# A change to a kernel

A Trainium2 kernel in raw Bass. Each change is traced through the code before it is run; then its result is given, and at the end why.

## The inputs

From the reference program:

~~~python
kernel_name = 'mk_flamingo_gated_d1_seqx_r4_7ec5dc'
~~~

The reference program's inputs, by name, type and shape:

~~~text
x: float32 [32, 112, 256]
ctx_512: float32 [32, 375, 128]
g_xattn: float32 [1]
g_ffn: float32 [1]
L0_xattn_Wq: float32 [256, 256]
L0_xattn_bq: float32 [256]
L0_xattn_Wk: float32 [128, 256]
L0_xattn_bk: float32 [256]
L0_xattn_Wv: float32 [128, 256]
L0_xattn_bv: float32 [256]
L0_xattn_Wo: float32 [256, 256]
L0_xattn_bo: float32 [256]
L0_ffn_Wg: float32 [256, 8]
L0_ffn_W1: float32 [8, 256, 1024]
L0_ffn_b1: float32 [8, 1024]
L0_ffn_W2: float32 [8, 1024, 256]
L0_ffn_b2: float32 [8, 256]
~~~

## The kernel

This version passes the check below. Parts that the changes do not touch are left out, as marked.

~~~python
import concourse.bass as bass
from concourse import mybir
from collections import namedtuple
from contextlib import ExitStack
F32 = mybir.dt.float32
F32R = mybir.dt.float32r
BF16 = mybir.dt.bfloat16
I32 = mybir.dt.int32
ALU = mybir.AluOpType
ACT = mybir.ActivationFunctionType
AXX = mybir.AxisListType.X
B, LQ, D = 32, 112, 256
LK, C = 375, 128
H, DK = 16, 16
NE, FF = 8, 1024
TOK = B * LQ
CAP = TOK * 2 // NE
NG = CAP // 128
# ... lines 19 to 25 left out
VW = 32
def wait(eng, sem, count):
    if not (isinstance(count, int) and count <= 0):
        eng.wait_ge(sem, count)
# ... lines 30 to 40 left out
def attention(nc, T, w, x, ctx_in, x1_out, xn_out):
    with ExitStack() as ctx:
        sem = Sems(nc, ctx, "a")
        def sb(name, shape, dt=F32):
            return ctx.enter_context(nc.sbuf_tensor("a_" + name, shape, dt))
        def banks(name, n=2):
            return [ctx.enter_context(nc.psum_tensor(f"a_{name}{i}", [128, 512], F32)) for i in range(n)]
# ... lines 48 to 65 left out
        V = [sb(f"V{i}", [128, 3, H, VW]) for i in range(2)]
# ... lines 67 to 69 left out
        O = sb("O", [128, 4 * LQ])
# ... lines 71 to 82 left out
        pT = banks("pT")
# ... lines 84 to 110 left out
        xt_ready, xt_copied, lg_ready, lg_copied = sem("xt_ready"), sem("xt_copied"), sem("lg_ready"), sem("lg_copied")
# ... lines 112 to 116 left out
        def live(b):
            return 0 <= b < B
# ... lines 119 to 140 left out
        def _(sp):
# ... lines 142 to 215 left out
        def _(act):
# ... lines 217 to 333 left out
        def _(dve):
# ... lines 335 to 397 left out
            def layernorm(b, k):
# ... lines 399 to 410 left out
                elif k % 3 == 1:
                    ins = dve.tensor_tensor(yy[:], y[:], y[:], ALU.mult)
                elif k % 3 == 2:
                    ins = dve.scalar_tensor_tensor(yy[:], yy[:], -0.5, var[:], ALU.mult, ALU.mult)
                else:
                    ins = dve.scalar_tensor_tensor(y[:], yy[:], 1.5, y[:], ALU.add, ALU.mult)
# ... lines 417 to 495 left out
        def _(pool):
# ... lines 497 to 510 left out
            for t, one in marks:
                pool.affine_select(out=t[:], in_=t[:], compare_op=ALU.not_equal, fill=one, base=0,
                                   pattern=[[-1, 128]], channel_multiplier=1).then_inc(ident_set, 1)
# ... lines 514 to 524 left out
        def _(pe):
            def x_transposes(g):
                wait(pe, xnt_copied, 2 * g)
                for k in range(2):
                    for b in range(4):
# ... lines 530 to 535 left out
                        last = pe.transpose(pT[k][:, b * LQ:(b + 1) * LQ], xin[g % 4][:, b, k * 128:(k + 1) * 128],
                                            T.ident[0:LQ, 0:LQ])
                    last.then_inc(xnt_ready, 1)
            def q_product(g, t):
                wait(pe, q_cut[t], 3 * g)
                for k in range(2):
                    pe.wait_ge(xnt_copied, 2 * g + k + 1)
                    last = pe.matmul(pQ[t][:, 0:4 * LQ], wq[:, k, t, :], xnT[:, k, :], start=(k == 0), stop=(k == 1))
# ... lines 544 to 548 left out
            def bank_free(m, pieces, u):
                at = [p[0] for p in pieces].index(u)
                for back in range(1, 6 * len(pieces)):
                    steps, k = divmod(at - back, len(pieces))
                    _, sem_, off, per, nth = pieces[k]
                    if live(m + steps + off):
                        pe.wait_ge(sem_, per * (m + steps + off) + nth)
                        return
            def scores_t(b, u):
# ... lines 558 to 562 left out
                wait(pe, exp_done, 12 * b + u - 1)
                for j in range(4):
                    h = 4 * quad + j
                    last = pe.matmul(pT[u % 2][:, j * LQ:(j + 1) * LQ], kst[b % 4][:, h, c * 128:(c + 1) * 128],
                                     q_of(b, slice(None), h), start=True, stop=True)
                last.then_inc(t_ready, 1)
            def scores_s(b, h):
                wait(pe, s_used, 16 * b + h - 1)
                pe.matmul(pS[h % 2][0:LQ, 0:LK], q_of(b, slice(0, ROWS), h), kst[b % 4][0:ROWS, h, 0:LK],
                          start=True, stop=True).then_inc(s_ready, 1)
            def weighted(b, quad):
                pe.wait_ge(exp_done, 12 * b + 3 * quad + 3)
                if quad == 0:
                    pe.wait_ge(v_copied, 2 * b + 2)
                    wait(pe, o_copied, b)
                for c in range(3):
                    n = KCH[c][1]
                    for j in range(4):
                        last = pe.matmul(pO[VW * j:VW * (j + 1), quad * LQ:(quad + 1) * LQ], V[b % 2][0:n, c, 4 * quad + j, :],
                                         P[(4 * b + quad) % 3][0:n, c, j * LQ:(j + 1) * LQ], start=(c == 0), stop=(c == 2),
                                         skip_group_check=True)
                if quad == 3:
                    last.then_inc(o_ready, 1)
            def keys(b, t, part):
# ... lines 587 to 589 left out
                else:
                    wait(pe, k_cut[0], 3 * b + (3 * t if b >= EARLY_K else 0))
                    wait(pe, k_cut[1], 3 * b)
# ... lines 593 to 602 left out
            def ct_transposes(b):
                pe.wait_ge(ctx_loaded[b % 2], 32 * (b // 2 + 1))
                for c, (k0, n) in enumerate(KCH):
                    last = pe.transpose(pM[1][:, k0:k0 + n], craw[b % 2][0:n, c, :], T.ident[0:n, 0:n])
                last.then_inc(ct_ready, 1)
# ... lines 608 to 611 left out
            def values(b, nth):
                if b == 0:
                    pe.wait_ge(wv_loaded, 16)
                for c in ((0, 1) if nth == 0 else (2,)):
                    k0, n = KCH[c]
                    last = pe.matmul(v_bank(b, nth)[0:n, c % 2 * D:(c % 2 + 1) * D], cT[b % 4][:, k0:k0 + n], wv[:],
                                     start=True, stop=True)
                last.then_inc(v_ready, 1)
# ... lines 620 to 622 left out
            for j in range(G):
# ... lines 624 to 662 left out
                if j < 4:
                    wait(pe, ct_copied, j)
# ... lines 665 to 668 left out
                if j == 0:
                    pe.wait_ge(bv_ready, 1)
                    pe.wait_ge(wo_loaded, 16)
                    for k in range(2):
                        last = pe.matmul(pK[0:LQ, 0:D], bv_wide[:, k, :], wo[:, k, :], start=(k == 0), stop=(k == 1))
                    last.then_inc(bo_ready, 1)
# ... lines 675 to 680 left out
            for m in range(FIRST, LAST):
# ... lines 682 to 688 left out
                for u in range(12):
# ... lines 690 to 693 left out
                    if u == 1 and live(m - 2):
# ... lines 695 to 698 left out
                        for k in range(2):
                            last = pe.matmul(pM[0][0:LQ, 0:NE], x2T[:, k * LQ:(k + 1) * LQ], wg[:, k, :], start=(k == 0),
                                             stop=(k == 1))
                        last.then_inc(lg_ready, 1)
                    if u == 1:
                        maxima_of(m + 2, 10)
                    if u == 6 and live(m):
                        bank_free(m, A_PIECES, 6)
                        pe.wait_ge(ot_used, m + 1)
                        for k in range(2):
                            last = pe.transpose(pM[0][:, k * LQ:(k + 1) * LQ], cc[m % 2][:, k * 128:(k + 1) * 128],
                                                T.ident[0:LQ, 0:LQ])
                        last.then_inc(cct_ready, 1)
# ... lines 712 to 715 left out
                    if u == 8 and live(m - 1):
                        bank_free(m, A_PIECES, 8)
                        pe.wait_ge(x2_ready, m)
                        for k in range(2):
                            last = pe.transpose(pM[0][:, k * LQ:(k + 1) * LQ], x2[(m - 1) % 2][:, k * 128:(k + 1) * 128],
                                                T.ident[0:LQ, 0:LQ])
                        last.then_inc(xt_ready, 1)
# ... lines 723 to 739 left out
                    if u == 3 and live(m):
                        bank_free(m, B_PIECES, 3)
                        pe.wait_ge(o_copied, m + 1)
                        for k in range(4):
                            last = pe.transpose(pM[1][0:LQ, k * 128:(k + 1) * 128], O[:, k * LQ:(k + 1) * LQ], T.ident[:])
                        last.then_inc(ot_ready, 1)
# ... lines 746 to 762 left out
                    if u == 9 and live(m):
                        bank_free(m, A_PIECES, 9)
                        pe.wait_ge(cct_copied, m + 1)
                        for k in range(2):
                            last = pe.matmul(pM[0][0:LQ, 0:D], ccT[:, k * LQ:(k + 1) * LQ], wo[:, k, :], start=(k == 0),
                                             stop=(k == 1))
                        last.then_inc(wo_ready, 1)
# ... lines 770 to 777 left out
def feed_forward_tiles(nc, T, ctx):
    def sb(name, shape, dt=F32):
        return ctx.enter_context(nc.sbuf_tensor(name, shape, dt))
    T.w1, T.w2 = sb("w1", [128, 2, FF]), sb("w2", [128, 8, D])
    T.w1h, T.w1l = ([sb(f"w1{p}{i}", [128, 2, FF], F32R) for i in range(2)] for p in "hl")
    T.w2hl = [sb(f"w2hl{i}", [128, 8, 2, D], F32R) for i in range(2)]
    T.w2h, T.w2l = ([w[:, :, q] for w in T.w2hl] for q in range(2))
    T.parts, T.place = sb("parts", [LQ, NE, 3, B], BF16), sb("place", [LQ, NE, 2, B])
    T.parts_e, T.place_e = sb("parts_e", [LQ, 3, B], BF16), sb("place_e", [LQ, 2, B])
    T.iota_b, T.iota_g, T.iota_p = sb("iota_b", [LQ, B]), sb("iota_g", [LQ, NG]), sb("iota_p", [LQ, 1])
    T.iota_l = sb("iota_l", [LQ, 128])
    T.hot, T.A = sb("hot", [LQ, B, NG], BF16), sb("A", [LQ, B, 5, NG], BF16)
    T.L = [sb(f"L{i}", [LQ, B // 4, 128], BF16) for i in range(4)]
    T.rt = sb("rt", [128, 5, NG])
    T.idx, T.gate = sb("idx", [128, NG], I32), sb("gate", [128, NG])
    sem = Sems(nc, ctx, "f")
    T.w_loaded, T.w_high, T.w_low = sem("w_loaded"), sem("w_high"), sem("w_low")
    T.listing, T.l_ready, T.l_used, T.idx_ready = sem("listing"), sem("l_ready"), sem("l_used"), sem("idx_ready")
    T.passed = sem("passed")
    T.spot, T.spot_i = sb("spot", [LQ, NE * B]), [sb(f"spot_i{i}", [LQ, NE * B], I32) for i in range(3)]
    T.spot_set, T.spots = sem("spot_set"), sem("spots")
LISTING = 11
def list_start(dve, T, at, expert):
    def link(k, ins):
        ins.then_inc(T.listing, 1)
        dve.wait_ge(T.listing, at(LISTING, k))
    wait(dve, T.l_used, at(4, 0))
# ... lines 805 to 809 left out
def list_hot(dve, T, at):
    def link(k, ins):
        ins.then_inc(T.listing, 1)
        dve.wait_ge(T.listing, at(LISTING, k))
# ... lines 814 to 817 left out
    dve.tensor_tensor(T.A[:, :, 1:4, :].rearrange("p b c g -> p c b g"), T.hot[:].unsqueeze(1).to_broadcast([LQ, 3, B, NG]),
                      T.parts_e[:].unsqueeze(3).to_broadcast([LQ, 3, B, NG]), ALU.mult).then_inc(T.listing, 1)
    dve.tensor_scalar(T.A[:, :, 4, :], T.hot[:], T.iota_p[:], None, ALU.mult).then_inc(T.listing, 1)
def all_places(dve, T):
    pi, hi_i, lo_i = T.spot_i
    dve.wait_ge(T.spot_set, 1)
    dve.tensor_scalar(pi[:].rearrange("p (c h) -> p h c", h=2), T.spot[:].rearrange("p (h c) -> p h c", h=2), -1.0, -1.0,
                      ALU.mult, ALU.add).then_inc(T.spots, 1)
# ... lines 826 to 829 left out
    for q, whole in enumerate((hi_i, lo_i)):
        dve.tensor_copy(T.place[:, :, q, :], whole[:].rearrange("p (e b) -> p e b", e=NE)).then_inc(T.spots, 1)
    dve.wait_ge(T.spots, 5)
def list_rows(dve, T, at, j):
    n = B // 4
    wait(dve, T.l_used, at(4, j - 3))
    dve.tensor_tensor(T.L[j][:], T.iota_l[:].unsqueeze(1).to_broadcast([LQ, n, 128]),
                      T.place_e[:, 1, j * n:(j + 1) * n].unsqueeze(2).to_broadcast([LQ, n, 128]), ALU.is_equal)\
       .then_inc(T.l_ready, 1)
def list_products(pe, T, at, pR, j, made=None):
# ... lines 840 to 842 left out
    for b in range(B // 4):
        k = j * (B // 4) + b
        last = pe.matmul(pR[:, 0:5 * NG], T.L[j][:, b, :], T.A[:, k].rearrange("p c g -> p (c g)"),
                         start=(k == 0), stop=(k == B - 1))
    last.then_inc(T.l_used, 1)
def list_end(dve, T, at, pR):
    def link(k, ins):
        ins.then_inc(T.listing, 1)
        dve.wait_ge(T.listing, at(LISTING, k))
    dve.wait_ge(T.l_used, at(4, 4))
    link(7, dve.tensor_copy(T.rt[:].rearrange("p c g -> p (c g)"), pR[:, 0:5 * NG]))
    wait(dve, T.idx_ready, at(2, 0))
    link(8, dve.scalar_tensor_tensor(T.idx[:], T.rt[:, 0, :], float(LQ), T.rt[:, 4, :], ALU.mult, ALU.add))
    link(9, dve.tensor_tensor(T.gate[:], T.rt[:, 1, :], T.rt[:, 2, :], ALU.add))
    link(10, dve.tensor_tensor(T.gate[:], T.gate[:], T.rt[:, 3, :], ALU.add))
    dve.tensor_scalar(T.gate[:], T.gate[:], T.gf[:], None, ALU.mult).then_inc(T.listing, 1)
def weights_high(act, T, p, at):
    act.wait_ge(T.w_loaded, at(32, 32))
    for k in range(4):
        src, h = ((T.w1, T.w1h[p]) if k < 2 else (T.w2, T.w2h[p]))
        part = (slice(None), k) if k < 2 else (slice(None), slice(4 * (k - 2), 4 * (k - 1)))
        act.activation(h[part], src[part], ACT.Copy).then_inc(T.w_high, 1)
def weights_low(eng, T, p, at, k):
    src, h, l = ((T.w1, T.w1h[p], T.w1l[p]) if k < 2 else (T.w2, T.w2h[p], T.w2l[p]))
    part = (slice(None), k) if k < 2 else (slice(None), slice(4 * (k - 2), 4 * (k - 1)))
    eng.wait_ge(T.w_high, at(4, k + 1))
    eng.tensor_tensor(l[part], src[part], h[part].bitcast(F32), ALU.subtract).then_inc(T.w_low, 1)
# ... lines 870 to 874 left out
def routing(nc, T, W1, W2):
    EB = NE * B
    with ExitStack() as ctx:
        sem = Sems(nc, ctx, "r")
        def sb(name, shape, dt=F32):
            return ctx.enter_context(nc.sbuf_tensor("r_" + name, shape, dt))
        def banks(name, n=2):
            return [ctx.enter_context(nc.psum_tensor(f"r_{name}{i}", [128, 512], F32)) for i in range(n)]
        en = sb("en", [LQ, EB])
        S = sb("S", [LQ, EB])
# ... lines 885 to 896 stand in the diff
        apart = sb("apart", [LQ, B // 4, 128])
# ... lines 898 to 904 stand in the diff
        parts_set, far, last_rows = sem("parts_set"), sem("far"), sem("last_rows")
# ... lines 906 to 913 stand in the diff
        def _(sp):
            load_weights(sp, T, W1, W2, slice(0, D), slice(0, FF))
            sp.wait_ge(T.w_loaded, 32)
        @block.gpsimd
        def _(pool):
            def then(ins):
                ins.then_inc(consts, 1)
                then.n += 1
                pool.wait_ge(consts, then.n)
            then.n = 0
# ... lines 924 to 929 stand in the diff
            then(pool.iota(T.iota_l[:], pattern=[[1, 128]], base=0, channel_multiplier=0, allow_small_or_imprecise_dtypes=True))
            then(pool.memset(ones[:], 1.0))
            then(pool.memset(same[:], 1.0))
            Q = B // 2
            blocks = same[:].rearrange("p (e q) -> p e q", q=Q)
            then(pool.affine_select(out=blocks, in_=blocks, compare_op=ALU.is_ge, fill=0.0, base=0,
                                    pattern=[[-Q, NE], [0, Q]], channel_multiplier=1))
            then(pool.affine_select(out=blocks, in_=blocks, compare_op=ALU.is_ge, fill=0.0, base=Q - 1,
                                    pattern=[[Q, NE], [0, Q]], channel_multiplier=-1))
            then(pool.affine_select(out=below[:], in_=same[:], compare_op=ALU.is_ge, fill=0.0, base=-1,
                                    pattern=[[1, 128]], channel_multiplier=-1))
            first, second, third = (T.parts[:, :, k, :] for k in range(3))
            s_of = S[:].rearrange("p (e b) -> p e b", e=NE)
            pool.wait_ge(v, 4)
            pool.tensor_copy(first, s_of).then_inc(parts_set, 1)
            pool.wait_ge(parts_set, 1)
            pool.tensor_tensor(s_of, s_of, first, ALU.subtract).then_inc(parts_set, 1)
# ... lines 947 to 949 left out
            pool.tensor_tensor(third, s_of, second, ALU.subtract).then_inc(parts_set, 1)
            pool.wait_ge(parts_set, 4)
            pool.tensor_copy(T.parts_e[:], T.parts[:, 0]).then_inc(T.listing, 1)
            for k in range(4):
                weights_low(pool, T, 0, at, k)
        @block.scalar
        def _(act):
# ... lines 957 to 964 stand in the diff
            for b in range(n):
                ins = act.activation(apart[:, b], T.iota_l[:], ACT.Abs, scale=-1.0, bias=T.place_e[:, 1, 3 * n + b:3 * n + b + 1])
            ins.then_inc(far, 1)
            act.wait_ge(far, 1)
            act.activation(T.L[3][:], apart[:], ACT.Relu, scale=-1.0, bias=ones[0:LQ, 0:1]).then_inc(last_rows, 1)
            act.activation(T.spot[:], pP[0:LQ, 0:EB], ACT.Copy).then_inc(T.spot_set, 1)
        @block.tensor
        def _(pe):
            pe.wait_ge(v, 4)
            for h in range(2):
                last = pe.transpose(pT[:, h * LQ:(h + 1) * LQ], Sr[:, h * 128:(h + 1) * 128], T.ident[0:LQ, 0:LQ])
            last.then_inc(pe_done, 1)
            pe.wait_ge(consts, 9)
            def total(k):
                pe.wait_ge(counted, k)
                pe.matmul(pC[:, 0:3], same[:], cnt[:], start=True, stop=True).then_inc(summed, 1)
            for k in range(ROUNDS):
                total(k + 1)
            pe.wait_ge(counted, ROUNDS + 1)
            pe.matmul(pC[:, 0:1], same[:], cnt[:, 0:1], start=True, stop=False)
            pe.matmul(pC[:, 0:1], below[:], ceq[:], start=False, stop=True).then_inc(summed, 1)
            pe.wait_ge(counted, ROUNDS + 2)
            pe.matmul(pC[:, 2:3], below[:], row[:], start=True, stop=True).then_inc(summed, 1)
            pe.wait_ge(counted, ROUNDS + 3)
            for h in range(2):
                last = pe.transpose(pP[0:LQ, h * 128:(h + 1) * 128], sel[:, h * LQ:(h + 1) * LQ], T.ident[:])
            last.then_inc(summed, 1)
# ... lines 992 to 996 left out
        def _(dve):
            n = [0]
            def link(ins):
                n[0] += 1
                ins.then_inc(v, 1)
                dve.wait_ge(v, n[0])
            link(dve.tensor_scalar(en[:].rearrange("p (e b) -> p e b", e=NE), T.lg[:].rearrange("p (b e) -> p e b", e=NE),
                                   -87.0, None, ALU.max))
            dve.wait_ge(act_done, 1)
            link(dve.tensor_scalar(en[:], en[:], 1.0, None, ALU.add))
            link(dve.reciprocal(S[:], en[:]))
            link(dve.tensor_scalar(Sr[:].rearrange("p (h c) -> p h c", h=2), S[:].rearrange("p (c h) -> p h c", h=2),
                                   2.0 ** 64, 2.0 ** -62, ALU.mult, ALU.max))
# ... lines 1010 to 1017 stand in the diff
                                            accum_out=cnt[:, j:j + 1])
# ... lines 1019 to 1025 stand in the diff
                dve.wait_ge(v, at + 2)
            for k in range(4):
                counts()
                best(k, n[0], k % 2)
# ... lines 1030 to 1062 stand in the diff
            dve.wait_ge(summed, ROUNDS + 1)
            dve.tensor_scalar(quota[:], pC[:, 0:1], float(CAP), 0.0, ALU.subtract, ALU.min).then_inc(v, 1)
            dve.tensor_tensor_scan(gts[:], ones[:], gt[:], 0.0, ALU.mult, ALU.add).then_inc(v, 1)
            dve.wait_ge(v, n[0])
            link(dve.scalar_tensor_tensor(cum[:], eqs[:], quota[:], gts[:], ALU.max, ALU.subtract))
            dve.tensor_copy(row[:], cum[:, 2 * LQ - 1:2 * LQ]).then_inc(counted, 1)
            link(dve.scalar_tensor_tensor(eq[:], eqs[:], quota[:], eq[:], ALU.is_ge, ALU.mult))
            link(dve.tensor_tensor(sel[:], eq[:], gt[:], ALU.add))
            dve.wait_ge(summed, ROUNDS + 2)
            link(dve.tensor_copy(quota[:], pC[:, 2:3]))
            dve.scalar_tensor_tensor(sel[:], cum[:], quota[:], sel[:], ALU.add, ALU.mult).then_inc(counted, 1)
            dve.wait_ge(summed, ROUNDS + 3)
            link(dve.tensor_scalar(pi[:].rearrange("p (c h) -> p h c", h=2),
                                   pP[0:LQ, 0:EB].rearrange("p (h c) -> p h c", h=2)[:, :, 0:B // 2], -1.0, -1.0, ALU.mult, ALU.add))
# ... lines 1077 to 1089 left out
def experts(nc, T, xn, W1, b1, W2, b2, out):
    CHUNK = [(0, 4), (4, NG)]
    with ExitStack() as ctx:
        sem = Sems(nc, ctx, "e")
        def sb(name, shape, dt=F32):
            return ctx.enter_context(nc.sbuf_tensor("e_" + name, shape, dt))
        def banks(name, n=2):
            return [ctx.enter_context(nc.psum_tensor(f"e_{name}{i}", [128, 512], F32)) for i in range(n)]
# ... lines 1098 to 1100 left out
        idx, gate = [sb(f"idx{i}", [128, NG], I32) for i in range(2)], [sb(f"gate{i}", [128, NG]) for i in range(2)]
        ex = sb("ex", [128, NG, D])
        exh, exl = sb("exh", [128, 2, CAP], F32R), sb("exl", [128, 2, CAP], F32R)
        hid = [sb(f"hid{i}", [128, 512]) for i in range(4)]
        hh, hl = sb("hh", [128, 8, CAP], F32R), sb("hl", [128, 8, CAP], F32R)
        y = [sb(f"y{i}", [128, D]) for i in range(NG)]
        p1, p2, pT, pR = banks("p1", 3), banks("p2"), banks("pT"), banks("pR", 1)[0]
        b1_loaded, b1_t, b1_c, b1_e = sem("b1_loaded"), sem("b1_t"), sem("b1_c"), sem("b1_e")
        b2_loaded = [sem("b2_loaded0"), sem("b2_loaded1")]
        gathered, added = [sem("gathered0"), sem("gathered1")], sem("added")
        xt_ready, xh_done, xl_done = sem("xt_ready"), sem("xh_done"), sem("xl_done")
# ... lines 1112 to 1114 left out
        def run(eng, step):
            def static(s):
                step(s // 2, s % 2, lambda off: 0 <= s + off < NE)
            static(-1)
            static(0)
            with eng.Fori(0, (NE - 4) // 2) as i:
                for r in (1, 2):
                    step(i, r, lambda off: True)
            for s in range(NE - 3, NE):
                static(s)
        def count(i, r, off, per, add):
            return i * (2 * per) + ((r + off) * per + add)
        def of(i, r, off):
            return lambda per, add: count(i, r, off, per, add)
        def fills(i, r, off, per, add=0):
            return i * per + ((r + off) // 2 * per + add)
        @block.sync
        def _(sp):
            sp.dma_start(b1raw[:], b1.rearrange("e (c p) -> (e c) p", p=128)).then_inc(b1_loaded, 16)
            def step(i, r, live):
                if live(0) and live(1):
                    wait_alone(sp, T.w_high, count(i, r, 0, 4, 4), passed)
                    wait_alone(sp, T.w_low, count(i, r, 0, 4, 4), passed)
                    if isinstance(i, int) and i == 0 and r == 0:
                        sp.wait_ge(gathered[0], 16 * 4)
                        sp.wait_ge(gathered[1], 16 * 3)
                    load_weights(sp, T, W1, W2, bass.ds(count(i, r, 1, D, 0), D), bass.ds(count(i, r, 1, FF, 0), FF))
                if live(1):
                    wait_alone(sp, y_read, count(i, r, -1, NG, NG), passed)
# ... lines 1144 to 1149 stand in the diff
                if live(1):
                    p = (r + 1) % 2
                    wait_alone(pool, y_done, count(i, r, -1, NG, NG), passed)
                    wait_alone(pool, added, count(i, r, -1, 16 * NG, 16 * NG), passed)
                    wait_alone(pool, T.listing, count(i, r, 1, LISTING, LISTING), passed)
                    pool.tensor_copy(idx[p][:], T.idx[:]).then_inc(T.idx_ready, 1)
                    pool.tensor_copy(gate[p][:], T.gate[:]).then_inc(T.idx_ready, 1)
                    wait_alone(pool, T.idx_ready, count(i, r, 1, 2, 2), passed)
                    wait_alone(pool, xt_ready, count(i, r, 0, 4, 4), passed)
                    for g in range(NG):
                        pool.indirect_dma_start(out=ex[:, g, :], out_offset=None, in_=xn,
                                                in_offset=bass.IndirectOffsetOnAxis(ap=idx[p][:, g:g + 1], axis=0))\
                            .then_inc(gathered[0 if g < CHUNK[0][1] else 1], 16)
                if live(0):
                    wait_alone(pool, added, count(i, r, -1, 16 * NG, 16 * NG), passed)
                    for g in range(NG):
                        wait_alone(pool, y_done, count(i, r, 0, NG, g + 1), passed)
# ... lines 1167 to 1179 stand in the diff
                    act.wait_ge(b1_e, count(i, r, 0, 1, 1))
                    for c, (g0, g1) in enumerate(CHUNK):
                        n = (g1 - g0) * 128
                        for f in range(8):
                            k = 8 * c + f
                            act.wait_ge(h_ready, count(i, r, 0, 16, k + 1))
                            wait(act, hl_done, count(i, r, 0, 16, k - 3))
# ... lines 1187 to 1201 stand in the diff
                    for g in range(3):
                        scaled(g)
                if live(1):
                    tokens_high(0)
# ... lines 1206 to 1212 stand in the diff
                    scaled(6)
            run(act, step)
        @block.vector
        def _(dve):
            def step(i, r, live):
                new = of(i, r, 2)
                first = isinstance(i, int) and i == 0 and r == 0
# ... lines 1220 to 1225 stand in the diff
                        for f in range(8):
                            k, cols = 8 * c + f, slice(g0 * 128, g1 * 128)
# ... lines 1228 to 1233 stand in the diff
                                if k == 12:
                                    list_end(dve, T, near, pR)
                            else:
                                if live(2) and k == 1:
                                    list_start(dve, T, new, at)
                                if live(2) and k in (4, 7, 10, 13):
                                    list_rows(dve, T, new, (k - 4) // 3)
                    dve.wait_ge(b2_loaded[r % 2], fills(i, r, 0, 16, 16))
                def result(g):
                    dve.wait_ge(y_ready, count(i, r, 0, NG, g + 1))
                    wait(dve, added, count(i, r, -1, 16 * NG, 16 * NG))
# ... lines 1245 to 1256 stand in the diff
                        if live(1):
                            weights_low(dve, T, (r + 1) % 2, of(i, r, 1), g)
                        if live(2) and g == 2 and not first:
                            list_end(dve, T, new, pR)
                        if g == 2 and first:
                            list_start(dve, T, new, at)
                if live(1):
                    tokens_low(0)
                if not live(0):
                    all_places(dve, T)
                    list_start(dve, T, new, at)
                if first:
                    list_rows(dve, T, new, 0)
                if live(0):
# ... lines 1271 to 1277 stand in the diff
                if live(0):
                    result(5)
                if first:
                    list_rows(dve, T, new, 3)
                if live(0):
                    result(6)
                if first:
                    list_end(dve, T, new, pR)
            run(dve, step)
        @block.tensor
        def _(pe):
            pe.wait_ge(b1_loaded, 16)
            pe.transpose(pT[0][:, 0:64], b1raw[:], T.ident[0:64, 0:64]).then_inc(b1_t, 1)
# ... lines 1291 to 1296 stand in the diff
                    for c, (g0, g1) in enumerate(CHUNK):
                        n, cols = (g1 - g0) * 128, slice(g0 * 128, g1 * 128)
                        pe.wait_ge(xl_done, count(i, r, 0, 4, 2 * c + 2))
                        for f in range(8):
                            if 8 * c + f >= 3:
                                pe.wait_ge(hh_done, count(i, r, 0, 16, 8 * c + f - 2))
                            fs, j = slice(f * 128, (f + 1) * 128), 0
                            for k in range(2):
                                for w, v in ((wh, exh), (wh, exl), (wl, exh)):
# ... lines 1306 to 1311 stand in the diff
                def second(g0, g1):
                    for g in range(g0, g1):
                        if g in (0, 4):
                            pe.wait_ge(hl_done, count(i, r, 0, 16, 8 if g == 0 else 16))
                        wait(pe, y_read, count(i, r, 0, NG, g - 1))
                        rows = slice(g * 128, (g + 1) * 128)
                        for f in range(8):
                            pe.matmul(p2[g % 2][:], hh[:, f, rows], T.w2hl[r % 2][:, f].rearrange("p q d -> p (q d)"),
                                      start=(f == 0), stop=(f == 7), skip_group_check=True)
                            last = pe.matmul(p2[g % 2][:, 0:D], hl[:, f, rows], T.w2h[r % 2][:, f, :], start=False,
                                             stop=(f == 7), skip_group_check=True)
                        last.then_inc(y_ready, 1)
                new = of(i, r, 2)
                if live(0):
                    second(0, 2)
                if live(0) and live(2) and not first:
                    for j in range(4):
# ... lines 1329 to 1347 stand in the diff
                    second(5, NG)
                if first:
                    for j in range(4):
                        list_products(pe, T, new, pR, j)
            run(pe, step)
def flamingo_gated_layer(nc, x, ctx_512, g_xattn, g_ffn, Wq, bq, Wk, bk, Wv, bv, Wo, bo, Wg, W1, b1, W2, b2, out):
    T = Tiles()
    x, out = x.rearrange("b p d -> (b p) d"), out.rearrange("b p d -> (b p) d")
    xn = nc.dram_tensor("xn_scratch", [TOK, D], F32, kind="Internal").ap()
    with ExitStack() as ctx:
        T.lg = ctx.enter_context(nc.sbuf_tensor("lg", [LQ, B * NE], F32))
        T.ident = ctx.enter_context(nc.sbuf_tensor("ident", [128, 128], F32))
        T.identb = ctx.enter_context(nc.sbuf_tensor("identb", [128, 128], BF16))
        T.gf = ctx.enter_context(nc.sbuf_tensor("gf", [128, 1], F32))
# ... lines 1362 to 1387 left out
~~~

## The check

Each version is built for the chip and then run in the instruction-level simulator with its race detector on. The run must end, and the outputs must be finite and agree with the reference within bounds. A version can fail by a data race, a semaphore race, a deadlock, NaN or inf, wrong values, a read of memory that it has not written, or a refusal by the build. The simulator fills memory that was never written with NaN and refuses most reads of bytes that still belong to an earlier tile.

## Change 1, to the kernel above

~~~diff
--- before.py
+++ after.py
@@ -885,12 +885,15 @@
         Sr = sb("Sr", [LQ, EB])
         ST = sb("ST", [128, 2 * LQ])
         junk = sb("junk", [128, 3, 2 * LQ], BF16)
-        tries = sb("tries", [128, 3])
+        held_tries = sb("tries", [128, 4])
+        tries = held_tries[:, 1:4]
         held = [sb(f"held{i}", [128, 4]) for i in range(2)]
         power = sb("power", [128, 1])
-        passing, low = [sb(f"passing{i}", [128, 1]) for i in range(2)], [sb(f"low{i}", [128, 1]) for i in range(2)]
+        passing, cand = sb("passing", [128, 1]), sb("cand", [128, 1])
         hits = sb("hits", [128, 3], BF16)
-        factors = sb("factors", [128, 5, 3])
+        FINE = 11
+        factors, spans = sb("factors", [128, 4, 3]), sb("spans", [128, FINE, 4])
+        units = sb("units", [128, FINE, 4])
         cnt, ceq, row = sb("cnt", [128, 3], BF16), sb("ceq", [128, 1], BF16), sb("row", [128, 1], BF16)
         quota = sb("quota", [128, 1])
         gt, eq, eqs, gts, cum, sel, ones = (sb(n, [128, 2 * LQ]) for n in ("gt", "eq", "eqs", "gts", "cum", "sel", "ones"))
@@ -898,7 +901,8 @@
         same, below = sb("same", [128, 128], BF16), sb("below", [128, 128], BF16)
         pi, hi_i, lo_i = (sb(n, [LQ, B], I32) for n in ("pi", "hi_i", "lo_i"))
         pF = banks("pF", 1)[0]
-        gaps, base = [pF[:, 16 + 4 * i:19 + 4 * i] for i in range(3)], sb("base", [128, 3])
+        spans_in, steps = pF[:, 16:16 + 4 * FINE], pF[:, 64:64 + 4 * FINE].rearrange("p (r j) -> p r j", j=4)
+        base = sb("base", [128, 4])
         pT, pC, pP, pR = banks("pT", 1)[0], banks("pC", 1)[0], banks("pP", 1)[0], banks("pR", 1)[0]
         v, pe_done, act_done, consts = sem("v"), sem("pe_done"), sem("act_done"), sem("consts")
         factors_set, factors_in = sem("factors_set"), sem("factors_in")
@@ -906,8 +910,8 @@
         counted, summed = sem("counted"), sem("summed")
         block = ctx.enter_context(nc.Block())
         FACTORS = [[2.0 ** 32, 2.0 ** 64, 2.0 ** 96], [2.0 ** 8, 2.0 ** 16, 2.0 ** 24], [4.0, 16.0, 64.0],
-                   [1.5, 2.0, 3.0], [0.125, 0.25, 0.375]]
-        ROUNDS = 4 + 11
+                   [1.5, 2.0, 3.0]]
+        ROUNDS = 4 + FINE
         def at(per, add):
             return add
         @block.sync
@@ -924,6 +928,11 @@
             for k, row_of in enumerate(FACTORS):
                 for j, f in enumerate(row_of):
                     pool.memset(factors[:, k, j:j + 1], f).then_inc(factors_set, 1)
+            for r in range(FINE):
+                pool.memset(units[:, r], 2.0 ** (-3 - 2 * r)).then_inc(factors_set, 1)
+            pool.iota(spans[:], pattern=[[0, FINE], [1, 4]], base=0, channel_multiplier=0, allow_small_or_imprecise_dtypes=True)                .then_inc(factors_set, 1)
+            pool.wait_ge(factors_set, 13 + FINE)
+            pool.tensor_tensor(spans[:], spans[:], units[:], ALU.mult).then_inc(factors_set, 1)
             then(pool.iota(T.iota_b[:], pattern=[[1, B]], base=0, channel_multiplier=0, allow_small_or_imprecise_dtypes=True))
             then(pool.iota(T.iota_g[:], pattern=[[1, NG]], base=0, channel_multiplier=0, allow_small_or_imprecise_dtypes=True))
             then(pool.iota(T.iota_p[:], pattern=[[0, 1]], base=0, channel_multiplier=1, allow_small_or_imprecise_dtypes=True))
@@ -957,8 +966,9 @@
             act.wait_ge(v, 1)
             act.activation(en[:].rearrange("p (e b) -> p e b", e=NE), en[:].rearrange("p (e b) -> p e b", e=NE), ACT.Exp, scale=-1.0)\
                .then_inc(act_done, 1)
-            act.wait_ge(factors_set, 15)
-            act.activation(pF[:, 0:15], factors[:].rearrange("p a b -> p (a b)"), ACT.Copy).then_inc(factors_in, 1)
+            act.wait_ge(factors_set, 14 + FINE)
+            act.activation(pF[:, 0:12], factors[:].rearrange("p a b -> p (a b)"), ACT.Copy).then_inc(factors_in, 1)
+            act.activation(spans_in, spans[:].rearrange("p r j -> p (r j)"), ACT.Copy).then_inc(factors_in, 1)
             weights_high(act, T, 0, at)
             act.wait_ge(T.listing, 2)
             n = B // 4
@@ -1010,8 +1020,8 @@
             dve.wait_ge(pe_done, 1)
             link(dve.tensor_copy(ST[:], pT[:, 0:2 * LQ]))
             link(dve.memset(held[0][:, 3:4], 2.0 ** -62))
-            dve.wait_ge(factors_in, 1)
-            link(dve.tensor_scalar(tries[:], pF[:, 0:3], held[0][:, 3:4], None, ALU.mult))
+            dve.wait_ge(factors_in, 2)
+            link(dve.tensor_scalar(tries, pF[:, 0:3], held[0][:, 3:4], None, ALU.mult))
             def counts():
                 for j in range(3):
                     ins = dve.tensor_scalar(junk[:, j], ST[:], tries[:, j:j + 1], None, ALU.is_ge, ALU.add,
@@ -1019,7 +1029,7 @@
                 ins.then_inc(counted, 1)
             def best(k, at, r):
                 dve.wait_ge(summed, k + 1)
-                dve.scalar_tensor_tensor(held[r][:, 0:3], pC[:, 0:3], float(CAP), tries[:], ALU.is_ge, ALU.mult)\
+                dve.scalar_tensor_tensor(held[r][:, 0:3], pC[:, 0:3], float(CAP), tries, ALU.is_ge, ALU.mult)\
                    .then_inc(v, 1)
                 dve.wait_ge(v, at + 1)
                 dve.tensor_reduce(held[1 - r][:, 3:4], held[r][:], mybir.AxisListType.X, ALU.max).then_inc(v, 1)
@@ -1030,33 +1040,24 @@
                 n[0] += 2
                 now = held[1 - k % 2][:, 3:4]
                 if k < 3:
-                    link(dve.tensor_scalar(tries[:], pF[:, 3 * k + 3:3 * k + 6], now, None, ALU.mult))
+                    link(dve.tensor_scalar(tries, pF[:, 3 * k + 3:3 * k + 6], now, None, ALU.mult))
             link(dve.tensor_scalar(power[:].bitcast(I32), now.bitcast(I32), 0x7F800000, None, ALU.bitwise_and))
-            link(dve.tensor_scalar(gaps[0], pF[:, 12:15], power[:], None, ALU.mult))
-            link(dve.tensor_scalar(tries[:], gaps[0], now, None, ALU.add))
-            def step_of(r):
-                return gaps[r % 3][:, 0:1]
-            def raised(r, old):
-                return dve.scalar_tensor_tensor(low[r % 2][:], step_of(r), passing[r % 2][:], old, ALU.mult, ALU.add)
-            for r in range(ROUNDS - 4):
+            link(dve.tensor_scalar(steps, spans_in.rearrange("p (r j) -> p r j", j=4), power[:], None, ALU.mult))
+            link(dve.tensor_scalar(held_tries[:], steps[:, 0], now, None, ALU.add))
+            for r in range(FINE):
+                final = r == FINE - 1
                 counts()
-                if r > 0:
-                    n[0] += 1
-                    raised(r - 1, now).then_inc(v, 1)
-                    now = low[(r - 1) % 2][:]
-                if r < ROUNDS - 5:
-                    link(dve.tensor_scalar(gaps[(r + 1) % 3], gaps[r % 3], 0.25, None, ALU.mult))
-                    link(dve.tensor_scalar(base[:], gaps[(r + 1) % 3], now, None, ALU.add))
-                dve.wait_ge(v, n[0])
+                if not final:
+                    link(dve.tensor_scalar(base[:], steps[:, r + 1], held_tries[:, 0:1], None, ALU.add))
                 dve.wait_ge(summed, r + 5)
-                link(dve.tensor_scalar(hits[:], pC[:, 0:3], float(CAP), None, ALU.is_ge, ALU.add, accum_out=passing[r % 2][:]))
-                if r < ROUNDS - 5:
-                    link(dve.scalar_tensor_tensor(tries[:], step_of(r).to_broadcast([128, 3]), passing[r % 2][:], base[:], ALU.mult,
+                link(dve.tensor_scalar(hits[:], pC[:, 0:3], float(CAP), None, ALU.is_ge, ALU.add, accum_out=passing[:]))
+                if final:
+                    link(dve.scalar_tensor_tensor(cand[:], steps[:, r, 1:2], passing[:], held_tries[:, 0:1], ALU.mult, ALU.add))
+                else:
+                    link(dve.scalar_tensor_tensor(held_tries[:], steps[:, r, 1:2].to_broadcast([128, 4]), passing[:], base[:], ALU.mult,
                                                   ALU.add))
-            link(raised(ROUNDS - 5, now))
-            cand = low[(ROUNDS - 5) % 2][:]
-            dve.tensor_scalar(gt[:], ST[:], cand, None, ALU.is_gt, ALU.add, accum_out=cnt[:, 0:1])
-            dve.tensor_scalar(eq[:], ST[:], cand, None, ALU.is_equal, ALU.add, accum_out=ceq[:]).then_inc(counted, 1)
+            dve.tensor_scalar(gt[:], ST[:], cand[:], None, ALU.is_gt, ALU.add, accum_out=cnt[:, 0:1])
+            dve.tensor_scalar(eq[:], ST[:], cand[:], None, ALU.is_equal, ALU.add, accum_out=ceq[:]).then_inc(counted, 1)
             dve.wait_ge(counted, ROUNDS + 1)
             n[0] += 3
             dve.tensor_tensor_scan(eqs[:], ones[:], eq[:], 0.0, ALU.mult, ALU.subtract).then_inc(v, 1)
@@ -1144,6 +1145,7 @@
                     sp.dma_start(b2s[(r + 1) % 2][:], b2[bass.ds(count(i, r, 1, 1, 0), 1)].rearrange("a d -> (a d)")
                                  .partition_broadcast(128)).then_inc(b2_loaded[(r + 1) % 2], 16)
             run(sp, step)
+            sp.wait_ge(added, NE * NG * 16)
         @block.gpsimd
         def _(pool):
             def step(i, r, live):
@@ -1167,13 +1169,19 @@
                         pool.indirect_dma_start(out=out, out_offset=bass.IndirectOffsetOnAxis(ap=idx[r % 2][:, g:g + 1], axis=0),
                                                 in_=y[g][:], in_offset=None, compute_op=ALU.add).then_inc(added, 16)
             run(pool, step)
-            pool.wait_ge(added, NE * NG * 16)
         @block.scalar
         def _(act):
             act.wait_ge(b1_t, 1)
             act.activation(b1s[:], pT[0][:, 0:64], ACT.Copy).then_inc(b1_c, 1)
             act.wait_ge(b1_c, 1)
             def step(i, r, live):
+                first = isinstance(i, int) and i == 0 and r == 0
+                def tokens_high(c, off=1):
+                    g0, g1 = CHUNK[c]
+                    for kk in range(2):
+                        act.wait_ge(xt_ready, count(i, r, off, 4, 2 * c + kk + 1))
+                        act.activation(exh[:, kk, g0 * 128:g1 * 128], pT[kk][:, 0:(g1 - g0) * 128], ACT.Copy)\
+                           .then_inc(xh_done, 1)
                 if live(0):
                     b1e = b1s_of[r % 2]
                     act.activation(b1e[:], b1s[:, bass.ds(count(i, r, 0, 8, 0), 8)], ACT.Copy).then_inc(b1_e, 1)
@@ -1187,15 +1195,11 @@
                             act.activation(hid[k % 4][:, 0:n], p1[k % 3][:, 0:n], ACT.Gelu, bias=b1e[:, f:f + 1])
                             act.activation(hh[:, f, g0 * 128:g1 * 128], p1[k % 3][:, 0:n], ACT.Gelu, bias=b1e[:, f:f + 1])\
                                .then_inc(hh_done, 1)
+                            if first and k == 1:
+                                tokens_high(1, 0)
                 def scaled(g):
                     act.wait_ge(y_read, count(i, r, 0, NG, g + 1))
                     act.activation(y[g][:], y[g][:], ACT.Copy, scale=gate[r % 2][:, g:g + 1]).then_inc(y_done, 1)
-                def tokens_high(c):
-                    g0, g1 = CHUNK[c]
-                    for kk in range(2):
-                        act.wait_ge(xt_ready, count(i, r, 1, 4, 2 * c + kk + 1))
-                        act.activation(exh[:, kk, g0 * 128:g1 * 128], pT[kk][:, 0:(g1 - g0) * 128], ACT.Copy)\
-                           .then_inc(xh_done, 1)
                 if live(0) and live(1):
                     weights_high(act, T, (r + 1) % 2, of(i, r, 1))
                 if live(0):
@@ -1206,7 +1210,7 @@
                 if live(0):
                     scaled(3)
                     scaled(4)
-                if live(1):
+                if live(0) and live(1):
                     tokens_high(1)
                 if live(0):
                     scaled(5)
@@ -1220,6 +1224,12 @@
                 near = of(i, r, 1)
                 def at(per):
                     return count(i, r, 2, per, 0)
+                def tokens_low(c, off=1):
+                    g0, g1 = CHUNK[c]
+                    for kk in range(2):
+                        dve.wait_ge(xh_done, count(i, r, off, 4, 2 * c + kk + 1))
+                        dve.tensor_tensor(exl[:, kk, g0 * 128:g1 * 128], pT[kk][:, 0:(g1 - g0) * 128],
+                                          exh[:, kk, g0 * 128:g1 * 128].bitcast(F32), ALU.subtract).then_inc(xl_done, 1)
                 if live(0):
                     for c, (g0, g1) in enumerate(CHUNK):
                         n = (g1 - g0) * 128
@@ -1228,6 +1238,8 @@
                             dve.wait_ge(hh_done, count(i, r, 0, 16, k + 1))
                             dve.tensor_tensor(hl[:, f, cols], hid[k % 4][:, 0:n], hh[:, f, cols].bitcast(F32),
                                               ALU.subtract).then_inc(hl_done, 1)
+                            if first and k == 1:
+                                tokens_low(1, 0)
                             if first:
                                 if k in (1, 3, 5, 7):
                                     list_rows(dve, T, near, (k - 1) // 2)
@@ -1245,12 +1257,6 @@
                     dve.tensor_tensor(y[g][:], p2[g % 2][:, 0:D], b2s[r % 2][:], ALU.add).then_inc(y_half, 1)
                     dve.wait_ge(y_half, count(i, r, 0, NG, g + 1))
                     dve.tensor_tensor(y[g][:], p2[g % 2][:, D:2 * D], y[g][:], ALU.add).then_inc(y_read, 1)
-                def tokens_low(c):
-                    g0, g1 = CHUNK[c]
-                    for kk in range(2):
-                        dve.wait_ge(xh_done, count(i, r, 1, 4, 2 * c + kk + 1))
-                        dve.tensor_tensor(exl[:, kk, g0 * 128:g1 * 128], pT[kk][:, 0:(g1 - g0) * 128],
-                                          exh[:, kk, g0 * 128:g1 * 128].bitcast(F32), ALU.subtract).then_inc(xl_done, 1)
                 if live(0):
                     for g in range(4):
                         result(g)
@@ -1271,7 +1277,7 @@
                     result(4)
                 if first:
                     list_rows(dve, T, new, 1)
-                if live(1):
+                if live(0) and live(1):
                     tokens_low(1)
                 if first:
                     list_rows(dve, T, new, 2)
@@ -1291,6 +1297,16 @@
             pe.wait_ge(b1_c, 1)
             def step(i, r, live):
                 first = isinstance(i, int) and i == 0 and r == 0
+                def transposes(c, off=1):
+                    for kk in range(2):
+                        wait(pe, xl_done, count(i, r, off, 4, 2 * c + kk - 1))
+                        for g in range(*CHUNK[c]):
+                            last = pe.transpose(pT[kk][:, (g - CHUNK[c][0]) * 128:(g - CHUNK[c][0] + 1) * 128],
+                                                ex[:, g, kk * 128:(kk + 1) * 128], T.ident[:])
+                        last.then_inc(xt_ready, 1)
+                def keep_clock(n):
+                    for _ in range(n):
+                        pe.matmul(p1[2][:], T.w1h[0][:, 0, 0:128], T.w1h[0][:, 0, 0:512], start=True, stop=True)
                 if live(0):
                     wh, wl = T.w1h[r % 2], T.w1l[r % 2]
                     pe.wait_ge(T.w_low, count(i, r, 0, 4, 4))
@@ -1306,6 +1322,9 @@
                                     last = pe.matmul(p1[(8 * c + f) % 3][:, 0:n], w[:, k, fs], v[:, k, cols], start=(j == 0), stop=(j == 5))
                                     j += 1
                             last.then_inc(h_ready, 1)
+                            if first and 8 * c + f == 1:
+                                pe.wait_ge(gathered[1], 16 * 3)
+                                transposes(1, 0)
                             if first and 8 * c + f == 10:
                                 for j in range(4):
                                     list_products(pe, T, of(i, r, 1), pR, j)
@@ -1329,19 +1348,17 @@
                         list_products(pe, T, new, pR, j)
                 if live(0):
                     second(2, 4)
-                def transposes(c):
-                    for kk in range(2):
-                        wait(pe, xl_done, count(i, r, 1, 4, 2 * c + kk - 1))
-                        for g in range(*CHUNK[c]):
-                            last = pe.transpose(pT[kk][:, (g - CHUNK[c][0]) * 128:(g - CHUNK[c][0] + 1) * 128],
-                                                ex[:, g, kk * 128:(kk + 1) * 128], T.ident[:])
-                        last.then_inc(xt_ready, 1)
+                if not live(0):
+                    pe.wait_ge(T.w_high, 4)
+                    keep_clock(15)
                 if live(1):
                     pe.wait_ge(gathered[0], count(i, r, 1, 16 * 4, 16 * 4))
                     transposes(0)
+                if not live(0):
+                    keep_clock(6)
                 if live(0):
                     second(4, 5)
-                if live(1):
+                if live(0) and live(1):
                     pe.wait_ge(gathered[1], count(i, r, 1, 16 * 3, 16 * 3))
                     transposes(1)
                 if live(0):
~~~

### Trace

1. The hunks, in order.
- Buffers: `held_tries` [128,4] with `tries` as columns 1:4; single `passing` and `cand`; `factors` drops to [128,4,3]; new `spans` and `units` [128,11,4].
- PSUM bank `pF`: factors in 0:12, `spans_in` in 16:60, `steps` in 64:108; `base` grows to four columns.
- `FACTORS` loses a row; `ROUNDS` = 4 + 11 = 15, as before.
- Pool fills `units` and `spans` and counts on `factors_set`.
- ACT makes two copies into `pF`, `factors_in` reaching 2.
- DVE: new wait, new fine search.
- SP takes over the last `added` wait from Pool.
- ACT, DVE and PE in `experts`: the second chunk of expert 0 moves from step -1 into step 0 after k == 1.
- PE: `keep_clock` matmuls on `p1[2]` in step -1.

2. `factors_set`. Twelve factor memsets, eleven unit memsets and one iota make 24. `pool.wait_ge(factors_set, 13 + FINE)` asks for 24, so the product sees finished inputs; this wait matters because the Trainium skill's GPSIMD page says consecutive Pool instructions are no barrier between its cores. The product brings 25, and `act.wait_ge(factors_set, 14 + FINE)` asks for 25. The only incrementer is Pool, and each wait asks for the full total at its point, so no mixture of increments can meet it early.

3. `pF`. Do the ranges collide or does a bank conflict arise? The ranges 0:12, 16:60 and 64:108 are disjoint within 512 columns. ACT writes twice; DVE first reads after `dve.wait_ge(factors_in, 2)`. From there DVE alone touches the bank, while PE writes `pC`, a different tensor and bank. `steps` is fp32, legal for a DVE write into PSUM. Its instruction has one PSUM tensor input; `power` is a pointer scalar.

4. Values of the fine search. `spans[r][j]` = j * 2^(-3-2r), so `steps[:, 0]` is power times 0, 0.125, 0.25, 0.375. The removed row was 0.125, 0.25, 0.375, and each removed round multiplied by 0.25; `2.0 ** (-3 - 2 * r)` does the same. `held_tries` becomes now, now+s, now+2s, now+3s, so column 0 carries the old `low`.
- r = 0: `counts()` uses columns 1:4; `base` = `steps[:, 1]` + column 0; PE's sum gives `summed` 5; `passing` is p in 0..3; the new `held_tries` is s0*p + now + j*s1. Column 0 is now + s0*p, which is what `raised` used to compute.
- r = 5: the same form, with `steps[:, 6]` existing.
- r = 10: `final` skips `base`, so index 11 is never formed; `cand` = s10*p + column 0, s10 being power * 2^-23.
The values agree with the old search.

5. Orders in the fine search. Is `held_tries` rewritten while `counts()` reads it? The rewrite follows `dve.wait_ge(summed, r + 5)`, which needs `counted` r + 5, raised by the last count. Is any value read stale on DVE, where the skill warns that a same-engine read needs a wait? `power`, `steps`, `held_tries`, `base`, `passing` and `cand` are each written under `link`, which waits on `v` at once. The dropped `dve.wait_ge(v, n[0])` served an unlinked `raised`, which is gone, so `n[0]` stays equal to the increments. The later `n[0] += 3` matches the same three raw increments. A single `passing` is safe, since its reader is linked before the next round writes it.

6. Coverage of new memory. `held_tries[:, 0:1]` is unwritten through the coarse rounds, where only columns 1:4 are used; its first read is in `base`, after the full write `held_tries[:]`. The final `scalar_tensor_tensor` takes in0 from PSUM and in1 from SBUF, so at most one tensor input is in PSUM. `hits` and the `pC` reads are unchanged.

7. The end of `experts`. `sp.wait_ge(added, NE * NG * 16)` is 896, the total of 56 scatters; only the full total meets it. Pool may finish its stream earlier, but SP stays in the block until the data lands.

8. Step -1 after the change (i = -1, r = 1). PE waits `T.w_high` 4, which ACT raised in `routing` through `weights_high(act, T, 0, at)`. `keep_clock(15)` reads `w1h[0]`, column block 0, written by k = 0 there; the next `weights_high` writes `w1h[1]`. Output is [128,512] fp32, one bank, start and stop both true. Does any reader see it? ACT reads `p1[k % 3]` for k = 2 only after `h_ready` 3, and PE's k = 2 group starts with `start=(j == 0)`, on the same in-order PE. The junk is overwritten.
Then `gathered[0]`: -128 + 128 + 64 = 64, and `transposes(0)` brings `xt_ready` to 2. ACT and DVE follow with `tokens_high(0)` and `tokens_low(0)`, giving `xh_done` 2 and `xl_done` 2.

9. Step 0. Could the moved work deadlock? PE waits `xl_done` 2 for c = 0, met in step 8. It issues f = 0 and 1 with no `hh_done` wait, raising `h_ready` to 2, then waits `gathered[1]` 48. Pool issued all seven gathers in step -1, where its `xt_ready` target is -8 + 4 + 4 = 0. `transposes(1, 0)` waits `xl_done` 1 and 2, both met, and brings `xt_ready` to 4.
ACT at k = 0, 1 has `hl_done` targets -3 and -2, then waits `xt_ready` 3 and 4. DVE finishes k = 0, 1 after `hh_done` 2 and waits `xh_done` 3 and 4. None of these waits points back to a later k. PE's f = 3 wants `hh_done` 1, and c = 1 wants `xl_done` 4, which `tokens_low(1, 0)` gives.

10. Races around the move. `pT[0]` is overwritten after `xl_done` 1, and DVE's read itself followed ACT's through `xh_done`; the same holds for `pT[1]`. ACT and DVE therefore never share a bank at once. `exh` and `exl` columns 512:896 are written while PE reads 0:512. Could Pool refill `ex` for expert 1 too early? Its gathers sit behind `wait_alone(pool, xt_ready, count(i, r, 0, 4, 4), passed)`, which is 4 in step 0, now reached only after the moved transposes. Hence `gathered[1]` also cannot hold next-expert increments at the 48 wait.

11. Later trips. In step 0, `transposes(0)` for expert 1 waits `xl_done` 3 and 4, and chunk 1 waits `gathered[1]` 96 and `xl_done` 5 and 6; `xt_ready` goes to 8. In step 1 through the loop, `first` is false and `live` is always true, so the old path remains. Step 7 has `live(1)` false and skips all transposes. Totals are four per expert everywhere, each chunk being done exactly once. Names hold as well: `first` is defined ahead of each use on ACT, DVE and PE, and the helpers' `g0, g1` are local.

12. Weighing. The riskiest new access is PE's rewrite of `pT`, with reads of `ex`, in the middle of expert 0. It is closed by `wait(pe, xl_done, count(i, r, off, 4, 2 * c + kk - 1))` and Pool's `xt_ready` 4. No fault was found in the search, the counts or the operands. Left-out lines, such as block ends and `wait_alone`, keep some doubt. The forecast is a pass.

Verdict before the run: it passes the check (chance of passing: 88 in 100).

### Result

The version passed the check. It also gave the right result on a Trainium2 chip.

## Why change 1 passed

A near version failed with a data race:

~~~text
PsumBankConflict: PSUM bank conflict (core 0): DVE READ(r_pF0) and the earlier Activation WRITE(r_pF0) both use PSUM bank 0, partitions 0-31, and nothing orders them: the earlier instruction is Activation instruction #920 and engine DVE is only synchronized with Activation instructions through #919.
Prior Instruction I-12304 : ACT Activation wait:S[r_factors_set]>=56 out=[dt.float32@r_pF0_set+16:[[512, 128], [1, 44]]] in=[dt.float32@r_spans_set:[[44, 128], [1, 44]], 0, 1, 0] func=ActivationFunctionType.Copy  update:S[r_factors_in]++1
[cut]
~~~

From that version to this one (the hunks that bear on the fault; 2 others are left out):

~~~diff
--- before.py
+++ after.py
@@ -964,8 +967,7 @@
             act.activation(en[:].rearrange("p (e b) -> p e b", e=NE), en[:].rearrange("p (e b) -> p e b", e=NE), ACT.Exp, scale=-1.0)\
                .then_inc(act_done, 1)
-            act.wait_ge(factors_set, 12)
+            act.wait_ge(factors_set, 14 + FINE)
             act.activation(pF[:, 0:12], factors[:].rearrange("p a b -> p (a b)"), ACT.Copy).then_inc(factors_in, 1)
-            act.wait_ge(factors_set, 12 + 4 * FINE)
-            act.activation(spans_in, spans[:], ACT.Copy).then_inc(factors_in, 1)
+            act.activation(spans_in, spans[:].rearrange("p r j -> p (r j)"), ACT.Copy).then_inc(factors_in, 1)
             weights_high(act, T, 0, at)
             act.wait_ge(T.listing, 2)
@@ -1019,5 +1021,5 @@
             link(dve.tensor_copy(ST[:], pT[:, 0:2 * LQ]))
             link(dve.memset(held[0][:, 3:4], 2.0 ** -62))
-            dve.wait_ge(factors_in, 1)
+            dve.wait_ge(factors_in, 2)
             link(dve.tensor_scalar(tries, pF[:, 0:3], held[0][:, 3:4], None, ALU.mult))
             def counts():
@@ -1041,5 +1043,4 @@
                     link(dve.tensor_scalar(tries, pF[:, 3 * k + 3:3 * k + 6], now, None, ALU.mult))
             link(dve.tensor_scalar(power[:].bitcast(I32), now.bitcast(I32), 0x7F800000, None, ALU.bitwise_and))
-            dve.wait_ge(factors_in, 2)
             link(dve.tensor_scalar(steps, spans_in.rearrange("p (r j) -> p r j", j=4), power[:], None, ALU.mult))
             link(dve.tensor_scalar(held_tries[:], steps[:, 0], now, None, ALU.add))
~~~

The weakest place is PSUM tensor `pF`. ACT now writes it twice, `pF[:, 0:12]` and then `spans_in` (columns 16:60), both in one bank. DVE's first read is `link(dve.tensor_scalar(tries, pF[:, 0:3], held[0][:, 3:4], None, ALU.mult))`. Disjoint columns are no protection: the Trainium skill's PSUM page states that two engines on one bank and quadrant collide even at different addresses. The line that keeps it right is `dve.wait_ge(factors_in, 2)` ahead of that read, since ACT's second copy brings the semaphore to 2.

The near version had `dve.wait_ge(factors_in, 1)` there and `dve.wait_ge(factors_in, 2)` only before `steps`. Its message names ACT instruction #920, the copy to `r_pF0_set+16` waiting `factors_set` >= 56 (12 + 4 * 11), with DVE synchronized only through #919. The first copy raises `factors_in` to 1, so #919 is likely that one. The DVE read is likely one of the coarse-round reads of factors, which precede the later wait; the message does not name it.

The fine search and the moved second chunk of expert 0 hold as traced. The run passed, and the chip result was right.

The trace in hindsight. The forecast was right. Step 3 decided it: it placed both ACT writes before DVE's first read through `dve.wait_ge(factors_in, 2)` and left DVE alone in the bank afterwards. No step's conclusion proved false here, but step 2's reason for the Pool wait does not fit: that hazard is for a core reading partitions that another core wrote, and `spans` and `units` both cover all 128 partitions from 0, so each core reads only what it wrote itself. Recounted: 12 + 11 + 1 = 24 and then 25 on `factors_set`; 64 on `gathered[0]` in step -1; 56 scatters of 16 make 896. Step 12 ranked the mid-expert rewrite of `pT` as riskiest and closed it properly, although the near version broke at `pF`. The pass settles step 12's doubt over left-out block ends and `wait_alone` for this run.

To carry over. When a second write by one engine is added to a PSUM bank that another engine reads, check that the reader's first wait covers that write too, unless the write itself is ordered after those reads, even where the columns are disjoint.
